# A change to a kernel

A Trainium2 kernel in raw Bass. Each change is traced through the code before it is run; then its result is given, and at the end why.

## The inputs

The reference program's inputs, by name, type and shape:

~~~text
x: float32 [6250, 128]
src: int32 [106250]
dst: int32 [106250]
edge_attr_64: float32 [106250, 64]
L0_gnn_W1: float32 [3, 128, 256]
L0_gnn_b1: float32 [3, 256]
L0_gnn_gamma: float32 [3, 256]
L0_gnn_beta: float32 [3, 256]
L0_gnn_W2: float32 [3, 256, 128]
L0_gnn_b2: float32 [3, 128]
L1_gnn_nw0: float32 [64, 128]
L1_gnn_ew0: float32 [64, 64]
L1_gnn_fnw0: float32 [128, 128]
L1_gnn_fnb0: float32 [128]
L1_gnn_few0: float32 [128, 128]
L1_gnn_feb0: float32 [128]
L1_gnn_g0: float32 [128]
L1_gnn_b0: float32 [128]
L1_gnn_nw1: float32 [64, 128]
L1_gnn_ew1: float32 [64, 128]
L1_gnn_fnw1: float32 [128, 128]
L1_gnn_fnb1: float32 [128]
L1_gnn_few1: float32 [128, 128]
L1_gnn_feb1: float32 [128]
L1_gnn_g1: float32 [128]
L1_gnn_b1: float32 [128]
L1_gnn_nw2: float32 [64, 128]
L1_gnn_ew2: float32 [64, 128]
L1_gnn_fnw2: float32 [128, 128]
L1_gnn_fnb2: float32 [128]
L1_gnn_few2: float32 [128, 128]
L1_gnn_feb2: float32 [128]
L1_gnn_g2: float32 [128]
L1_gnn_b2: float32 [128]
~~~

## The kernel

This version passes the check below. Parts that the changes do not touch are left out, as marked.

~~~python
from contextlib import ExitStack
import concourse.bass as bass
from concourse import mybir
F32, I32, BF16 = mybir.dt.float32, mybir.dt.int32, mybir.dt.bfloat16
U8, F8 = mybir.dt.uint8, mybir.dt.float8e4
ALU = mybir.AluOpType
ACT = mybir.ActivationFunctionType
AX = mybir.AxisListType.X
N, E, D, DE, HID, HALF = 6250, 106250, 128, 64, 256, 64
ROW = D + HALF
L = 3
P = 128
# ... lines 13 to 17 left out
GE = P * J
NG = -(-E // GE)
LAST = E - (NG - 1) * GE
W = P // 3
WW = 2 * W
# ... lines 23 to 25 left out
NPAIR, SLOTS = NG // 2, RING // 2
EPS_MSG, EPS = 1e-7, 1e-5
# ... lines 28 to 34 left out
CUT = 3250
PAIRS = 55
WHOLE = 5
SLOTS3 = 3
# ... lines 39 to 42 left out
BLOCKS = -(-N // P)
NR = P * BLOCKS
PITCH = 1024
SPAN = 8192
UNIT = 4
UNITS = -(-BLOCKS // UNIT)
REGIONS = [(0, [500, 500]), (1000, [500, 500]), (2000, [500, 500])]
STEP_BLOCKS = 2.75
def pairs_of(c):
    edges = 17 * CH * (c + 1)
    return min(PAIRS, -(-int(edges + 16 * (CH * (c + 1)) ** 0.5) // GE // 2) + 1)
def step_of(n):
    return max(0, int((n - 3) / STEP_BLOCKS))
def slot_of(i):
    return (i if i < WHOLE else i - WHOLE - 1) % SLOTS3
# ... lines 58 to 65 stand in the diff
    for r, (at, widths) in enumerate(REGIONS):
        for width in widths:
            chunks += 1
            for n in range(width // CH):
                jobs.append((step_of(BLOCKS * (r + 1) - 1) + 3, CUT + at + n * CH, chunks, False))
            at += width
    out, now = [], -1
    for ready, node, least, sparse in sorted(jobs):
        now = max(now + 1, ready)
# ... lines 75 to 84 left out
class At:
    def __init__(self, base, off):
        self.base, self.off = base, off
    def __sub__(self, lag):
        return At(self.base, self.off - lag)
    def inside(self, n):
        return self.base is not None or 0 <= self.off < n
    def times(self, m, c=0):
        return self.off * m + c if self.base is None else self.base * m + (self.off * m + c)
def pipeline(e, n, unroll, peel, tail, body):
    end = peel + (n - peel - 1) // unroll * unroll
    for i in range(peel):
        body(At(None, i))
    with e.Fori(peel, end, unroll) as base:
        base = e.bass.s_assert_within(base, peel, end - unroll,
                                      skip_runtime_bounds_check_because="the loop counts by its step")
        for u in range(unroll):
            body(At(base, u))
    for i in range(end, n + tail):
        body(At(None, i))
def wait(e, sem, i, m=1, c=None):
# ... lines 106 to 108 left out
def gnn_kernel(nc, a, out):
    with ExitStack() as ctx:
# ... lines 111 to 117 left out
        msg_table = dram("msg_table", [NR, D])
        adjacency = dram("adjacency", [4 * SPAN * PITCH, 1], U8)
        split_table = dram("split_table", [NR, 6 * D], BF16)
# ... lines 121 to 126 left out
        acc = sb("acc", [P, 2, 2 * NCH * D])
        second = acc[:, 1, :]
# ... lines 129 to 139 left out
        onehot = sb("onehot", [P, RING, J, P])
# ... lines 141 to 173 left out
        xmax = sb("xmax", [P, 2 * NCH])
        negc = sb("negc", [P, 1])
        flag = sb("flag", [1, 1], I32)
        params = sb("params", [P, 7 + 2 * HID])
# ... lines 178 to 203 left out
        def by_node(v):
# ... lines 205 to 211 left out
        def stores(e, S, names, n):
            for b, name in enumerate(names):
                e.wait_ge(S(name), 32 * len(range(b, n, len(names))))
        def by_sixteens(e, to, of, done, rows=TILE):
            split = rows // 16 * 16
            e.dma_start(to[0:split], of[0:split]).then_inc(done, 16)
            e.dma_start(to[split:rows], of[split:rows]).then_inc(done, 16)
# ... lines 219 to 224 left out
        TABLE = ["table0", "table1", "table2", "table3"]
# ... lines 226 to 245 left out
        def setup_dve(e, S, done):
# ... lines 247 to 261 left out
            for h in range(2):
                then(e.tensor_copy(small[0:GT, h:h + 1], row_f[h][:, 0:1]))
                e.tensor_scalar(relw[h], row_f[h], small[0:GT, h:h + 1], None, ALU.subtract).then_inc(S("relw"), 1)
# ... lines 265 to 314 left out
        def shift_rest(e, S):
# ... lines 316 to 318 left out
            e.tensor_scalar(negc[:, :], ps[3][:, 0:1], -1.0, None, ALU.mult).then_inc(S("shift"), 1)
            e.tensor_scalar(small[0:1, 10:11], small[0:1, 12:13], RANGE, small[0:1, 10:11], ALU.is_gt, ALU.max).then_inc(S("shift"), 1)
            e.wait_ge(S("shift"), 2)
            e.tensor_copy(flag[0:1, 0:1], small[0:1, 10:11]).then_inc(S("shift"), 1)
        SHIFT = "max_col max_row max_one max_all shift".split()
        def row_stats(e, S, rows, i, t=None):
# ... lines 325 to 366 left out
        def reached(e, sem, n):
            if n > 0:
                e.wait_ge(sem, n)
        flat_hot = onehot[:, :, :, :].rearrange("p s j w -> p (s j w)")
        hot = [flat_hot[:, b * 2 * J * WW:(b + 1) * 2 * J * WW].rearrange("p (t w) -> p t w", w=WW) for b in range(SLOTS)]
        hot_b = [flat_hot[:, b * 2 * J * WW:b * 2 * J * WW + J * WW].bitcast(BF16).rearrange("p (t w) -> p t w", w=WW) for b in range(SLOTS)]
        pair_rows = ring[:, :, :, :].rearrange("p (b k) j c -> p b (k j) c", k=2)
        flat_ring = ring[:, :, :, :].rearrange("p s j c -> p (s j c)")
        PARTS3 = 2 * J * 3 * D
        pair_parts = [flat_ring[:, b * PARTS3:(b + 1) * PARTS3].bitcast(BF16).rearrange("p (t x) -> p t x", x=6 * D) for b in range(SLOTS3)]
        def pair_onehot(e, i, columns, to_hot=hot):
            pairs = bass.ds(i.times(2), 2)
            to = rel[:, pairs, :].rearrange("p g j -> p (g j)").rearrange("p (j o) -> p j o", o=1).broadcast_to([P, 2 * J, WW])
            at = columns.rearrange("p (o w) -> p o w", o=1).broadcast_to([P, 2 * J, WW])
            return e.tensor_tensor(to_hot[i.off % SLOTS], to, at, ALU.is_equal)
        SCATTERS, EACH = 8, 4
        eaT = [work[:, b, :] for b in range(4)]
        er0 = [pair_rows[:, b, :, 2 * D:2 * D + HALF] for b in range(SLOTS)]
        er0T = [pair_rows[:, b, :, D:D + HALF] for b in range(SLOTS)]
        term_out = [spare[:, 2 * b:2 * b + 2, :] for b in range(2)]
        own = slice(NEAR, NEAR + COLS)
        def summed0(k):
# ... lines 389 to 396 stand in the diff
                    e.dma_start(eaT[i.off % 4].rearrange("p (g q) -> p g q", g=2),
                                a["edge_attr"][pair_of(i), :, :].rearrange("g p q -> p g q")).then_inc(S(f"ea{i.off % 4}"), 16)
                if (i - 3).inside(NPAIR):
                    k = i - 3
                    wait(e, S("term"), k, 2)
# ... lines 402 to 416 stand in the diff
        def scatters(e, S):
            e.wait_ge(S("zero_fill"), 16 * 2 * len(REGIONS))
            e.wait_ge(S("addresses"), 1)
            for i in range(COLS):
# ... lines 421 to 429 left out
        def attributes_act(e, S):
            def step(i):
                if (i - 2).inside(NPAIR):
                    k = i - 2
                    for t in range(2):
                        wait(e, S("few_e0"), k, 2, t + 1)
                        if t == 0:
# ... lines 437 to 443 stand in the diff
                    b = i.off % 4
                    wait(e, S(f"ea{b}"), i, 4, 16 - 4 * b)
                    wait(e, S("er"), i - 2)
                    for h in range(J):
# ... lines 448 to 452 left out
                if (i - 1).inside(NPAIR):
# ... lines 454 to 456 left out
                    wait(e, S("onehot"), k)
                    wait(e, S("er"), k)
                    for t in range(2 * J):
                        ins = e.matmul(summed0(k), er0[b][:, t, :], hot[b][:, t, :], start=(t == 0), stop=(t == 2 * J - 1))
                    ins.then_inc(S("sums"), 1)
                    wait(e, S("erT"), k)
                    wait(e, S("term"), k - 1, 2)
                    for t in range(2):
                        half = slice(t * HALF, (t + 1) * HALF)
                        e.matmul(ps[2 + t][:, :], few0_e[t][half, :], er0T[b][half, :, :], start=True, stop=True).then_inc(S("few_e0"), 1)
# ... lines 467 to 533 left out
        def attributes_dve(e, S):
            late = 2
            columns = ps[6][:, 0:WW]
            e.tensor_copy(columns, iota_w[:, :]).then_inc(S("worse"), 1)
# ... lines 538 to 541 left out
            def onehot_of(i):
                wait(e, S("sums"), i - SLOTS)
                pair_onehot(e, i, columns).then_inc(S("onehot"), 1)
            def step(i):
                if i.base is None and i.off == 0:
                    onehot_of(i)
                if i.inside(NPAIR):
                    b = i.off % SLOTS
                    wait(e, S("e0"), i)
                    wait(e, S("sums"), i - SLOTS)
                    e.tensor_scalar(er0[b], ps[4 + i.off % 2][:, :].rearrange("p (j c) -> p j c", c=HALF), 0.0, None,
                                    ALU.max).then_inc(S("er"), 1)
                    wait(e, S("e0T"), i)
                    wait(e, S("few_e0"), i - SLOTS, 2)
                    e.tensor_scalar(er0T[b], ps[7][:, :].rearrange("p (j c) -> p j c", c=HALF), 0.0, None,
                                    ALU.max).then_inc(S("erT"), 1)
                if i.base is not None or i.off + 1 < NPAIR:
                    onehot_of(i - -1)
                if (i - late).inside(NPAIR):
                    k = i - late
                    w = window_start(e, At(k.base, k.off), 2)
                    wait(e, S("sums"), k)
# ... lines 564 to 570 stand in the diff
            STEP = 4
            STEPS = -(-TILES // STEP)
            FIRST = 6
            hrow = [work[0:TILE, b, 0:STEP * D].rearrange("p (k d) -> p k d", k=STEP) for b in range(4)]
            table = msg_table[0:N, :].rearrange("(c p k) d -> p c (k d)", p=TILE, k=2)
            def tiles(i):
                return range(i * STEP, min((i + 1) * STEP, TILES))
            def sync(e, S):
# ... lines 579 to 605 left out
                if not again:
                    e.wait_ge(S("turn"), STEPS)
                    attributes_sync(e, S)
            def pool(e, S):
                setup_pool(e, S)
# ... lines 611 to 622 stand in the diff
                done = [0]
                e.wait_ge(S("const"), 6)
                e.wait_ge(S("zeros"), 3)
                if not again:
# ... lines 627 to 633 left out
                for k in range(5):
                    at = slice(k * PART, (k + 1) * PART)
                    e.tensor_reduce(xmax[0:TILE, at], x_rows[:, at, :], AX, ALU.max).then_inc(S("xmax"), 1)
                e.wait_ge(S("xmax"), 5)
                e.tensor_tensor(xmax[0:TILE, :], xmax[0:TILE, :], sc[0:TILE, :], ALU.mult).then_inc(S("xmax"), 1)
                e.wait_ge(S("xmax"), 6)
                e.tensor_tensor(xmax[0:TILE, :], xmax[0:TILE, :], sh[0:TILE, :], ALU.add).then_inc(S("xmax"), 1)
                e.wait_ge(S("xmax"), 7)
                e.memset(small[:, 11:12], 0.0).then_inc(S("xmax"), 1)
                e.wait_ge(S("xmax"), 8)
                e.tensor_reduce(small[0:TILE, 11:12], xmax[0:TILE, :], AX, ALU.max).then_inc(S("max_col"), 1)
# ... lines 645 to 649 left out
            def act(e, S):
                if not again:
# ... lines 652 to 660 left out
                    e.dma_start(msg_table[N:NR, :], Z0[0:NR - N, 0:D]).then_inc(S("rest_rows"), 16)
# ... lines 662 to 665 left out
                for i in range(STEPS + 2):
                    if i < STEPS:
                        if i >= 4:
                            e.wait_ge(S("turn"), i - 3)
                            e.wait_ge(S(TABLE[i % 4]), 32 * (i // 4))
# ... lines 671 to 680 left out
                    e.activation(in_order(xT[:, at:at + n]), by_node(ps[4 + k % 4][:, 0:n]), ACT.Copy).then_inc(S("xT"), 1)
                if not again:
                    attributes_act(e, S)
            def pe(e, S):
# ... lines 685 to 699 left out
                if not again:
                    e.wait_ge(S("xT"), STEPS)
                    bad_pe(e, S)
                    e.wait_ge(S("weights"), 16)
                    attributes_pe(e, S)
            names = ("zeros half_zero need near indices starts src weights vecs row_f rel relw rel_out const worst worst_row v x0 x1 x2 x3 x4 "
# ... lines 706 to 712 stand in the diff
        def node_general(who, e, S):
            if who == "dve":
                def step(i):
                    q = acc[:, 0, cols(i)]
                    e.reciprocal(q, acc[:, 0, cols(i)]).then_inc(S("quot"), 1)
                    wait(e, S("quot"), i, 3, 1)
                    e.tensor_tensor(q, q, acc[:, 1, cols(i)], ALU.mult).then_inc(S("quot"), 1)
# ... lines 720 to 726 left out
        def relay(sweeps):
            def part(who, e, S):
                before = 1
                if who == "dve":
                    e.sem_inc(S("baton"), 1)
                for turns in sweeps:
                    def lap(g):
                        for k, (owner, step) in enumerate(turns):
                            if owner == who:
                                e.wait_ge(S("baton"), g.times(len(turns), k + before))
                                begin(e, S)
                                step(e, S, g)
                                begin(e, S)
                                e.drain()
                                e.sem_inc(S("baton"), 1)
                    with e.Fori(0, NG - 1, 1) as base:
                        lap(At(base, 0))
                    lap(At(None, NG - 1))
                    before += len(turns) * NG
                e.wait_ge(S("baton"), before)
                e.drain()
# ... lines 748 to 750 left out
        def bias(l, k):
# ... lines 752 to 782 left out
        def few0_of(e, bank, t, e0T):
            to = bank[:, :].rearrange("p (h t a q) -> p t h a q", h=2, t=2, a=2)[:, t, :, :, :]
            return e.matmul(to, few0_e[t][:, :], e0T.rearrange("p (h a) q -> p h a q", a=2), start=True, stop=True)
        def edges_general(attr, term):
# ... lines 787 to 789 left out
            er = ring[:, 1, :, 2 * D:2 * D + HALF]
# ... lines 791 to 801 left out
            def sums(e, S, g):
# ... lines 803 to 817 left out
            def few_e0(e, S, g):
# ... lines 819 to 835 left out
            turned = [("sync", load_attr)]
# ... lines 837 to 843 left out
            def part(who, e, S):
                if who == "dve":
                    e.memset(greatest, 0.0)
                    e.memset(acc[:, 0, :], TINY)
                    e.memset(acc[:, 1, :], 0.0)
                    e.drain()
                passes(who, e, S)
                node_general(who, e, S)
            return part
        def edge_layers_general():
# ... lines 854 to 888 left out
            def sums(e, S, g):
# ... lines 890 to 915 left out
        def gathered(e, S, i):
            s = i.off % RING
            wait(e, S(f"gather_rows{s}"), i, 8, 64 - 8 * s + 64 * L * sum(slot_of(k) == s // 2 for k in range(PAIRS)))
        def first_indices(e, S):
            for g in range(RING):
                e.activation(idx_ring[:, g, :], src_idx[:, g, :], ACT.Copy).then_inc(S("idx"), 1)
        def next_indices(e, S, i):
            if i.base is not None or i.off + RING < NG:
                e.activation(idx_ring[:, i.off % RING, :].rearrange("p (o j) -> p o j", o=1),
                             src_idx[:, bass.ds(i.times(1, RING), 1), :], ACT.Copy).then_inc(S("idx"), 1)
        def make_onehot(e, i, onehot):
            g = bass.ds(i.times(1), 1)
            to = rel[:, g, :].rearrange("p o j -> p (o j)").rearrange("p (j o) -> p j o", o=1).broadcast_to([P, J, W])
            at = iota_w[:, 0:W].rearrange("p (o w) -> p o w", o=1).broadcast_to([P, J, W])
            return e.tensor_tensor(onehot[:, i.off % RING, :, 0:W], to, at, ALU.is_equal)
        def window_start(e, i, by=1):
# ... lines 932 to 937 stand in the diff
            columns = ps[7][:, 0:WW]
            by_node = [work[0:WW, b, 0:2 * D] for b in range(2)]
            over_window = window_all[:, :, :].rearrange("p s c -> p (s c)").bitcast(F32)
            aggr = [over_window[:, GE + b * WW:GE + (b + 1) * WW] for b in range(3)]
            behind = acc[:, 0, CUT + WW:2 * NCH * D]
            behind_ring = flat_ring[:, SLOTS3 * 2 * J * 320:RING * J * 320]
            PARTS, VALUES = 3 * UNIT * D, 2 * UNIT * D
            values = [work[:, 2 * b:2 * b + 2, :].rearrange("p k q -> p (k q)") for b in range(3)] + [behind_ring[:, PARTS:PARTS + VALUES]]
            values = [t.rearrange("p (n x) -> p n x", n=UNIT) for t in values]
            in_rows = [behind[:, PARTS + b * GE:PARTS + (b + 1) * GE] for b in range(2)] + [numerators[:, 0:GE], over_window[:, 0:GE]]
            in_rows = [t.rearrange("p (n x) -> p n x", n=UNIT) for t in in_rows]
            split = [second[:, b * PARTS:(b + 1) * PARTS] for b in range(4)] + [behind_ring[:, 0:PARTS], behind[:, 0:PARTS]]
            split = [t.bitcast(BF16).rearrange("p (n q x) -> p n q x", n=UNIT, q=3) for t in split]
            counts = [spare[:, 2 * b:2 * b + 2, :].rearrange("p k q -> p (k q)").bitcast(U8).rearrange("p (n d) -> p n d", n=UNIT) for b in range(2)]
            products = [numerators[:, 0:GE], over_window[:, 0:GE]]
            by_block = msg_table.rearrange("(p b) d -> p b d", b=BLOCKS)
            split_by_block = split_table.rearrange("(p b) x -> p b x", b=BLOCKS)
            ALL_BLOCKS = len(REGIONS) * BLOCKS
            ALL_UNITS = len(REGIONS) * UNITS
            def blocks_of(u):
                return min(UNIT, BLOCKS - u * UNIT)
            def made_in(u):
                return u if u < 2 else 2 + (u - 2) % 4
# ... lines 961 to 966 stand in the diff
            def jobs_of(i):
                return [(n, node, least, sparse) for n, (at, node, least, sparse) in enumerate(JOBS) if at == i]
            def hid(h, node):
                return xT_all[:, node:node + CH] if h else acc[:, 0, in_acc(node):in_acc(node) + CH]
# ... lines 971 to 977 left out
            def turned(k):
# ... lines 979 to 982 left out
            def half_landed(e, S, k, h):
                e.wait_ge(S(f"gather_rows{2 * slot_of(k) + h}"), 64 * landed(layer, k))
            def sync(e, S):
                def load_rows(u):
                    n = blocks_of(u)
                    reached(e, S("v_mul"), u - 3)
                    e.dma_start(in_rows[u % 4][:, 0:n, :], by_block[:, u * UNIT:u * UNIT + n, :]).then_inc(S(f"rows_in{u % 4}"), 16)
                def load_counts(j):
                    r, u = divmod(j, UNITS)
                    n = blocks_of(u)
                    reached(e, S("dense"), j - 1)
                    region = adjacency[r * SPAN * PITCH:r * SPAN * PITCH + NR * PITCH, :].rearrange("(p b d) o -> p b (d o)", b=BLOCKS, d=PITCH)
                    e.dma_start(counts[j % 2][:, 0:n, :], region[:, u * UNIT:u * UNIT + n, :]).then_inc(S(f"counts_in{j % 2}"), 16)
                def load_split(j):
# ... lines 997 to 1008 stand in the diff
                    load_rows(u)
                load_counts(1)
                e.dma_start(params[:, :], a["params"][layer, :, :]).then_inc(S("params"), 16)
                for u in range(4, 8):
                    load_rows(u)
                load_split(2)
                load_counts(2)
                for u in range(8, UNITS):
                    load_rows(u)
                for j in range(3, ALL_UNITS):
                    load_split(j)
                    load_counts(j)
# ... lines 1021 to 1031 stand in the diff
                    e.wait_ge(S(f"rows_in{u % 4}"), 16 * (u // 4 + 1))
                    reached(e, S("v_low"), u - 3)
                    e.activation(values[u % 4][:, 0:n, 0:D], in_rows[u % 4][:, 0:n, :], ACT.Exp, bias=negc[:, :]).then_inc(S("v_exp"), 1)
                def high_rows(u):
                    n = blocks_of(u)
                    e.wait_ge(S("v_mul"), u + 1)
                    if u >= 6:
                        e.wait_ge(S(f"split_out{made_in(u)}"), stored_units(u - 4))
                    e.activation(split[made_in(u)][:, 0:n, 0, :], values[u % 4][:, 0:n, :], ACT.Copy).then_inc(S("v_high"), 1)
                def mid_rows_of(u):
                    n = blocks_of(u)
                    e.wait_ge(S("v_left"), u + 1)
                    e.activation(split[made_in(u)][:, 0:n, 1, :], values[u % 4][:, 0:n, :], ACT.Copy).then_inc(S("v_mid"), 1)
                def store_split(u):
                    n = blocks_of(u)
                    e.wait_ge(S("v_low"), u + 1)
                    e.dma_start(split_by_block[:, u * UNIT:u * UNIT + n, :], split[made_in(u)][:, 0:n, :, :].rearrange("p n q x -> p n (q x)")
                                ).then_inc(S(f"split_out{made_in(u)}"), 16)
                def unit(u):
                    if u + 1 < UNITS:
                        exp_rows(u + 1)
                    if u < UNITS:
                        high_rows(u)
                    if 0 <= u - 1 < UNITS:
# ... lines 1056 to 1064 stand in the diff
                            e.wait_ge(S("dense"), UNITS * (r + 1))
                            reached(e, S("evacuated"), 2 * (r - 1) + c + 1)
# ... lines 1067 to 1073 stand in the diff
                    if i == 0:
                        e.activation(acc[:, 0, 0:CUT + WW], xT_all[:, 0:CUT + WW], ACT.Copy).then_inc(S("kept"), 1)
                    if i == PAIRS:
                        for n, node, least, sparse in jobs_of(i - 1):
                            raise ValueError("a job stands in the step of the last pair")
# ... lines 1079 to 1087 stand in the diff
                        for h in range(2):
                            ins = e.activation(hid(h, node), ps[6][:, h * 256:h * 256 + CH], ACT.Identity, bias=b1[:, h:h + 1])
                        ins.then_inc(S("hid"), 1)
                    if i == PAIRS:
                        hid_of_tail(e, S, TAIL[2])
# ... lines 1093 to 1113 left out
                        e.bn_stats(stat6[:, h, node // CH, :], hid(h, node)).then_inc(S("stats"), 1)
            def pe(e, S):
                def block(n):
                    r, b = divmod(n, BLOCKS)
                    u, k = divmod(b, UNIT)
# ... lines 1119 to 1127 stand in the diff
                        if b == 0 and r > 0:
                            e.wait_ge(S("divisor_kept"), 2 * (r - 1) + c + 1)
                            e.wait_ge(S("product_kept"), 2 * (r - 1) + c + 1)
                        moving = counts[j % 2][:, k, at:at + width].bitcast(F8)
                        for kind in range(2):
                            for q in range(3):
                                ins = e.matmul(ps[2 + 2 * c + kind][:, 0:width], split[j % 2][:, k, q, kind * D:(kind + 1) * D], moving,
                                               start=(b == q == 0), stop=(b == BLOCKS - 1 and q == 2))
                        at += width
                    if k == blocks_of(u) - 1:
# ... lines 1138 to 1145 stand in the diff
                    if i == PAIRS:
                        W1_of_tail(e, S, TAIL[0])
                        W1_of_tail(e, S, TAIL[1])
                    k = i - 1
                    if 0 <= k < PAIRS:
# ... lines 1151 to 1157 stand in the diff
                                    ins = e.matmul(turned(k)[:, kind, :], pair_rows[:, b, t, (1 - kind) * D:(2 - kind) * D],
                                                   hot[k % SLOTS][:, t, :], start=(t == 0), stop=(t == 2 * J - 1))
                        else:
                            for t in range(2 * J):
                                if t % J == 0:
                                    half_landed(e, S, k, t // J)
                                for q in range(3):
                                    ins = e.matmul(ps[k % 2][0:WW, 0:2 * D], hot_b[k % SLOTS][:, t, :],
                                                   pair_parts[b][:, t, q * 2 * D:(q + 1) * 2 * D], start=(t == q == 0),
                                                   stop=(t == 2 * J - 1 and q == 2))
                        ins.then_inc(S("sums"), 1)
# ... lines 1169 to 1171 left out
                    for n, node, least, sparse in jobs_of(i):
                        if n == 0:
                            e.wait_ge(S("params"), 16)
# ... lines 1175 to 1182 left out
            def dve(e, S):
# ... lines 1184 to 1186 left out
                e.tensor_copy(columns, iota_w[:, :]).then_inc(S("zero"), 1)
                def times_rows(u):
                    n = blocks_of(u)
                    e.wait_ge(S("v_exp"), u + 1)
                    e.scalar_tensor_tensor(out=values[u % 4][:, 0:n, D:2 * D], in0=in_rows[u % 4][:, 0:n, :], scalar=EPS_MSG,
                                           in1=values[u % 4][:, 0:n, 0:D], op0=ALU.add, op1=ALU.mult).then_inc(S("v_mul"), 1)
                def left_rows(u):
                    n = blocks_of(u)
                    e.wait_ge(S("v_high"), u + 1)
                    t = values[u % 4][:, 0:n, :]
                    e.tensor_tensor(t, t, split[made_in(u)][:, 0:n, 0, :], ALU.subtract).then_inc(S("v_left"), 1)
                def low_rows(u):
                    n = blocks_of(u)
                    e.wait_ge(S("v_mid"), u + 1)
                    e.tensor_tensor(split[made_in(u)][:, 0:n, 2, :], values[u % 4][:, 0:n, :], split[made_in(u)][:, 0:n, 1, :],
                                    ALU.subtract).then_inc(S("v_low"), 1)
                def unit(u):
                    if u + 1 < UNITS:
                        times_rows(u + 1)
                    if u < UNITS:
# ... lines 1207 to 1225 stand in the diff
                    e.wait_ge(S("acc"), k + 1)
                    e.reciprocal(aggr[k % 3], sums[b][:, 0, 0:WW]).then_inc(S("over"), 1)
                def divide(k):
                    b = k % SLOTS
                    e.wait_ge(S("over"), k + 1)
                    e.tensor_tensor(aggr[k % 3], aggr[k % 3], sums[b][:, 1, 0:WW], ALU.mult).then_inc(S("quot"), 1)
# ... lines 1232 to 1239 left out
                def dense_columns(r, c):
                    first = CUT + REGIONS[r][0] + sum(REGIONS[r][1][0:c])
                    width = REGIONS[r][1][c]
                    return acc[:, 0, in_acc(first):in_acc(first) + width], xT_all[:, first:first + width], width
                def keep_divisors(r):
                    for c in range(len(REGIONS[r][1])):
                        to, x, width = dense_columns(r, c)
                        e.wait_ge(S("dense"), UNITS * (r + 1))
                        e.tensor_scalar(to, ps[2 + 2 * c][:, 0:width], TINY, None, ALU.max).then_inc(S("divisor_kept"), 1)
                def quotients(r, c):
                    to, x, width = dense_columns(r, c)
                    n = 2 * r + c
                    e.wait_ge(S("divisor_kept"), n + 1)
                    e.reciprocal(to, to).then_inc(S("dense_over"), 1)
                    e.wait_ge(S("dense_over"), n + 1)
                    e.wait_ge(S("product_kept"), n + 1)
                    e.tensor_tensor(to, to, products[c][:, 0:width], ALU.mult).then_inc(S("dense_quot"), 1)
                    e.wait_ge(S("dense_quot"), n + 1)
                    e.tensor_tensor(to, to, x, ALU.add).then_inc(S("evacuated"), 1)
                onehot_of(0)
                for i in range(PAIRS + 3):
                    for r in evacuated(i):
# ... lines 1262 to 1268 stand in the diff
                        e.scalar_tensor_tensor(out=m, in0=m, scalar=EPS_MSG, in1=pair_rows[:, b, :, D:2 * D], op0=ALU.add,
                                               op1=ALU.mult).then_inc(S("mexp"), 1)
                    k = i - late
                    placing = 0 <= k < PAIRS
                    if placing:
                        add_up(k)
                    if i + 1 < PAIRS:
# ... lines 1276 to 1295 left out
            def general_sync(e, S):
                e.dma_start(params[:, :], a["params"][layer, :, :]).then_inc(S("params"), 16)
                edges_general(attr, term)("sync", e, S)
                e.wait_ge(S("params"), 16)
# ... lines 1300 to 1303 left out
        def nodes_phase(last, whole):
# ... lines 1305 to 1334 left out
            def dve(e, S):
# ... lines 1336 to 1377 left out
                def out_rows(i):
# ... lines 1379 to 1385 left out
                    if (i - 2).inside(NCH):
                        k = i - 2
                        wait(e, S("turn"), k)
                        wait(e, S(TABLE[k.off % 4]), k, 8, -8 * (k.off % 4))
# ... lines 1390 to 1402 left out
            def act(e, S):
# ... lines 1404 to 1411 left out
                def out_rows(i):
                    if i.inside(NCH):
                        wait(e, S("W2"), i - 4)
                        for h in range(2):
                            ins = e.activation(hr[i.off % 4][:, h, :], hid(h, i.off * CH), ACT.Relu,
                                               bias=sh[:, h:h + 1], scale=sc[:, h:h + 1])
# ... lines 1418 to 1463 left out
            def sync(e, S):
                if last:
# ... lines 1466 to 1471 left out
                    for c in range(0, NCH, 2):
                        to = min(c + 2, NCH)
                        e.wait_ge(S("rows"), to)
# ... lines 1475 to 1487 left out
        for layer in range(L):
# ... lines 1489 to 1494 left out
        def hidden_phase():
# ... lines 1496 to 1503 left out
            def pe(e, S):
                def step(i):
# ... lines 1506 to 1523 left out
                    if (i - 5).inside(NCH):
# ... lines 1525 to 1529 left out
                        for t in range(2):
                            nodes = slice(k.times(CH, t), k.times(CH, CH), 2)
                            to = ps[6 + k.off % 2][0:TILE, t * ROW:(t + 1) * ROW]
# ... lines 1533 to 1535 left out
                        ins.then_inc(S("by_node"), 1)
                for i in range(NCH + 5):
                    step(At(None, i))
            def act(e, S):
                row_roots(e, S)
                def step(i):
# ... lines 1542 to 1544 left out
                    if (i - 3).inside(NCH):
                        k = i - 3
                        wait(e, S("fnw0"), k)
                        e.activation(ps[4][:, 256:256 + CH], ps[4][:, 0:CH], ACT.Relu, bias=bias(0, 0)).then_inc(S("y"), 1)
# ... lines 1549 to 1552 left out
                    if (i - 7).inside(NCH):
# ... lines 1554 to 1558 left out
                        e.activation(parts[b][:, :, 0, :], hrow[b], ACT.Copy).then_inc(S("high"), 1)
                pipeline(e, NCH, 4, 12, 7, step)
            def dve(e, S):
                e.memset(zero, 0.0).then_inc(S("zero"), 1)
                e.tensor_tensor(odd_rel, odd_rel, steps_of_pairs, ALU.subtract).then_inc(S("by_group"), 1)
                row_scales(e, S)
                e.wait_ge(S("by_group"), 1)
                def step(i):
                    if (i - 4).inside(NCH):
                        k = i - 4
                        wait(e, S("y"), k)
                        wait(e, S("by_node"), k - 4)
                        e.tensor_scalar(x1[k.off % 4], ps[4][:, 256:256 + CH], bias(0, 2), bias(0, 3), ALU.mult, ALU.add).then_inc(S("x1"), 1)
                    if (i - 1).inside(NCH):
# ... lines 1573 to 1575 left out
                        e.tensor_copy(in_order(xc[k.off % 2]), by_node(ps[k.off % 2][:, 0:CH])).then_inc(S("xc"), 1)
# ... lines 1577 to 1580 left out
                    if (i - 6).inside(NCH):
                        k = i - 6
                        b = k.off % 4
                        wait(e, S("by_node"), k)
                        wait(e, S(TABLE[b]), k, 8, -8 * b)
# ... lines 1586 to 1589 left out
                    if (i - 8).inside(NCH):
# ... lines 1591 to 1593 left out
                        e.tensor_tensor(rest[k.off % 2], hrow[k.off % 4], parts[k.off % 4][:, :, 0, :], ALU.subtract).then_inc(S("rest"), 1)
                pipeline(e, NCH, 4, 12, 8, step)
            def pool(e, S):
                def step(i):
# ... lines 1598 to 1607 left out
                    e.tensor_tensor(parts[b][:, :, 2, :], rest[b % 2], parts[b][:, :, 1, :], ALU.subtract).then_inc(S("low"), 1)
# ... lines 1609 to 1636 left out
        def edge_layers_phase():
# ... lines 1638 to 1655 left out
            def part(c):
                return slice(c.times(31), c.times(31) + HC) if c.base is None else bass.ds(c.times(31), HC)
# ... lines 1658 to 1707 left out
            def pe(e, S):
                def step(i):
# ... lines 1710 to 1742 left out
                    if (i - 7).inside(NG):
# ... lines 1744 to 1747 left out
                        wait(e, S("onehot"), k)
# ... lines 1749 to 1752 left out
                        ins.then_inc(S("sums"), 1)
                    c = chunk(i, 3)
                    if c is not None:
                        wait(e, S("agg"), c, 2, 2 * DONE + 2)
                        wait(e, S("out"), c, 1, 0)
                        e.matmul(ps[4][:, 0:HC], lin["fnw1"][:, :], Z1[:, part(c)], start=True, stop=True).then_inc(S("fnw1"), RING)
# ... lines 1759 to 1986 left out
        def final_nodes_phase():
# ... lines 1988 to 2009 left out
            def pe(e, S):
                e.wait_ge(S("b2_cols"), 1)
                e.matmul(ps[7][0:TILE, 0:D], b2_cols, ident[:, :], start=True, stop=True).then_inc(S("b2_rows"), 1)
                for i in range(NCH + LAG + 5):
# ... lines 2014 to 2039 left out
                    if 0 <= k < NCH:
# ... lines 2041 to 2044 left out
                        for t in range(2):
                            to = ps[6 + k % 2][0:TILE, t * ROW:(t + 1) * ROW]
# ... lines 2047 to 2230 left out
            def S(name):
                if name.startswith(("gather", "lasting")):
                    name = name + "_again" if again else name
                    if name not in gather_sems:
                        gather_sems[name] = sem(name)
                    return gather_sems[name]
                return shared[turn][used.index(name)]
# ... lines 2238 to 2280 left out
def laid_out(x, np):
# ... lines 2282 to 2297 left out
    def turned(name, swap=False):
# ... lines 2299 to 2313 left out
    return dict(
# ... lines 2315 to 2321 left out
        params=np.concatenate([halves(x["L0_gnn_b1"]), halves(x["L0_gnn_gamma"]), halves(x["L0_gnn_beta"]),
# ... lines 2323 to 2338 left out
~~~

## The check

Each version is built for the chip and then run in the instruction-level simulator with its race detector on. The run must end, and the outputs must be finite and agree with the reference within bounds. A version can fail by a data race, a semaphore race, a deadlock, NaN or inf, wrong values, a read of memory that it has not written, or a refusal by the build. The simulator fills memory that was never written with NaN and refuses most reads of bytes that still belong to an earlier tile.

## Change 1, to the kernel above

~~~diff
--- before.py
+++ after.py
@@ -58,8 +58,8 @@
 def landed(layer, i):
     slot = slot_of(i)
     return layer * sum(slot_of(k) == slot for k in range(PAIRS)) + sum(slot_of(k) == slot for k in range(i + 1))
-def free_after(i):
-    return max(0, i - SLOTS3 + 1 if i != WHOLE + 1 else i - 1)
+def free_after(i, whole):
+    return max(0, i - SLOTS3 + 1 if i != whole + 1 else i - 1)
 def dense_jobs():
     jobs = [(pairs_of(c) + 3, c * CH, pairs_of(c), True) for c in range(CUT // CH)]
     chunks = 0
@@ -389,8 +389,67 @@
             return ps[k.off % 2][0:HALF, 0:WW]
         def pair_of(i):
             return bass.ds(i.times(2), 2)
+        PARTS0, VALUES0 = 3 * UNIT * D, 2 * UNIT * D
+        AHEAD = 3 * UNITS + 5
+        rows0 = [acc[:, 0, b * GE:(b + 1) * GE].rearrange("p (n x) -> p n x", n=UNIT) for b in range(4)]
+        values0 = [acc[:, 0, 4 * GE + b * VALUES0:4 * GE + (b + 1) * VALUES0].rearrange("p (n x) -> p n x", n=UNIT) for b in range(4)]
+        split0 = [second[:, b * PARTS0:(b + 1) * PARTS0].bitcast(BF16).rearrange("p (n q x) -> p n q x", n=UNIT, q=3) for b in range(2)]
+        rows_by_block = msg_table.rearrange("(p b) d -> p b d", b=BLOCKS)
+        parts_by_block = split_table.rearrange("(p b) x -> p b x", b=BLOCKS)
+        def unit_at(i, first):
+            u = (i.off - first) // 3
+            return u if i.base is None and (i.off - first) % 3 == 0 and 0 <= u < UNITS else None
+        def width_of(u):
+            return min(UNIT, BLOCKS - u * UNIT)
+        def load_rows0(e, S, u):
+            n = width_of(u)
+            reached(e, S("v_mul"), u - 3)
+            e.dma_start(rows0[u % 4][:, 0:n, :], rows_by_block[:, u * UNIT:u * UNIT + n, :]).then_inc(S(f"rows_in{u % 4}"), 16)
+        def exp_rows0(e, S, u):
+            n = width_of(u)
+            if u == 0:
+                e.wait_ge(S("shift"), 1)
+            e.wait_ge(S(f"rows_in{u % 4}"), 16 * (u // 4 + 1))
+            reached(e, S("v_low"), u - 3)
+            e.activation(values0[u % 4][:, 0:n, 0:D], rows0[u % 4][:, 0:n, :], ACT.Exp, bias=negc[:, :]).then_inc(S("v_exp"), 1)
+        def times_rows0(e, S, u):
+            n = width_of(u)
+            e.wait_ge(S("v_exp"), u + 1)
+            e.scalar_tensor_tensor(out=values0[u % 4][:, 0:n, D:2 * D], in0=rows0[u % 4][:, 0:n, :], scalar=EPS_MSG,
+                                   in1=values0[u % 4][:, 0:n, 0:D], op0=ALU.add, op1=ALU.mult).then_inc(S("v_mul"), 1)
+        def high_rows0(e, S, u):
+            n = width_of(u)
+            e.wait_ge(S("v_mul"), u + 1)
+            reached(e, S(f"split_out{u % 2}"), 16 * (u // 2))
+            e.activation(split0[u % 2][:, 0:n, 0, :], values0[u % 4][:, 0:n, :], ACT.Copy).then_inc(S("v_high"), 1)
+        def left_rows0(e, S, u):
+            n = width_of(u)
+            e.wait_ge(S("v_high"), u + 1)
+            t = values0[u % 4][:, 0:n, :]
+            e.tensor_tensor(t, t, split0[u % 2][:, 0:n, 0, :], ALU.subtract).then_inc(S("v_left"), 1)
+        def mid_rows0(e, S, u):
+            n = width_of(u)
+            e.wait_ge(S("v_left"), u + 1)
+            e.activation(split0[u % 2][:, 0:n, 1, :], values0[u % 4][:, 0:n, :], ACT.Copy).then_inc(S("v_mid"), 1)
+        def low_rows0(e, S, u):
+            n = width_of(u)
+            e.wait_ge(S("v_mid"), u + 1)
+            e.tensor_tensor(split0[u % 2][:, 0:n, 2, :], values0[u % 4][:, 0:n, :], split0[u % 2][:, 0:n, 1, :],
+                            ALU.subtract).then_inc(S("v_low"), 1)
+        def store_split0(e, S, u):
+            n = width_of(u)
+            e.wait_ge(S("v_low"), u + 1)
+            e.dma_start(parts_by_block[:, u * UNIT:u * UNIT + n, :], split0[u % 2][:, 0:n, :, :].rearrange("p n q x -> p n (q x)")
+                        ).then_inc(S(f"split_out{u % 2}"), 16)
+        def split_stored0(e, S):
+            for b in range(2):
+                e.wait_ge(S(f"split_out{b}"), 16 * len(range(b, UNITS, 2)))
         def attributes_sync(e, S):
+            e.wait_ge(S("xmax"), 5)
             def step(i):
+                u = unit_at(i, 0)
+                if u is not None:
+                    load_rows0(e, S, u)
                 if i.inside(NPAIR):
                     wait(e, S("e0T"), i - 4)
                     begin(e, S)
@@ -402,15 +461,15 @@
                     begin(e, S)
                     e.dma_start(e0_few[pair_of(k), :, :].rearrange("g p q -> p g q"), term_out[k.off % 2]
                                 ).then_inc(S(f"term_out{k.off % 2}"), 16)
-            pipeline(e, NPAIR, SLOTS, SLOTS, 3, step)
+            pipeline(e, NPAIR, SLOTS, AHEAD, 3, step)
             for b in range(2):
                 e.wait_ge(S(f"term_out{b}"), 16 * (NPAIR // 2))
-        def pair_gathers(e, S, i):
+        def pair_gathers(e, S, i, whole):
             b = slot_of(i)
             for h in range(2):
                 for j in range(J):
                     t = h * J + j
-                    to, table = (pair_rows[:, b, t, 0:D], msg_table) if i < WHOLE else (pair_parts[b][:, t, :], split_table)
+                    to, table = (pair_rows[:, b, t, 0:D], msg_table) if i < whole else (pair_parts[b][:, t, :], split_table)
                     e.indirect_dma_start(out=to, out_offset=None, in_=table,
                                          in_offset=bass.IndirectOffsetOnAxis(ap=src_idx[:, 2 * i + h, j:j + 1], axis=0)
                                          ).then_inc(S(f"gather_rows{2 * b + h}"), 16)
@@ -437,7 +496,11 @@
                             wait(e, S(f"term_out{k.off % 2}"), k, 8, -8 * (k.off % 2))
                         to = term_out[k.off % 2].rearrange("p g q -> p (g q)").rearrange("p (h t q) -> p t h q", t=2, q=P)[:, t, :, :]
                         e.activation(to, ps[2 + t][:, :].rearrange("p (h q) -> p h q", q=P), ACT.Copy).then_inc(S("term"), 1)
-            pipeline(e, NPAIR, SLOTS, SLOTS, 2, step)
+                for first, part in ((7, store_split0), (5, mid_rows0), (3, high_rows0), (1, exp_rows0)):
+                    u = unit_at(i, first)
+                    if u is not None:
+                        part(e, S, u)
+            pipeline(e, NPAIR, SLOTS, AHEAD + 3, 2, step)
         def attributes_pe(e, S):
             def step(i):
                 if i.inside(NPAIR):
@@ -564,7 +627,11 @@
                     wait(e, S("agg0"), k - 1)
                     to = Z0[0:HALF, bass.ds(w, WW)]
                     e.tensor_tensor(to, to, summed0(k), ALU.add).then_inc(S("agg0"), 1)
-            pipeline(e, NPAIR, SLOTS, SLOTS, late, step)
+                for first, part in ((6, low_rows0), (4, left_rows0), (2, times_rows0)):
+                    u = unit_at(i, first)
+                    if u is not None:
+                        part(e, S, u)
+            pipeline(e, NPAIR, SLOTS, AHEAD + 3, late, step)
         def setup_phase(again):
             TILES = 2 * NCH
             PART = TILES // 5
@@ -611,12 +678,13 @@
                 if again:
                     return
                 scatters(e, S)
-                stores(e, S, TABLE, STEPS)
                 e.wait_ge(S("src"), 16)
                 e.wait_ge(S("rel_out"), 32)
-                e.wait_ge(S("er"), 1)
+                split_stored0(e, S)
+                e.wait_ge(S("sums"), NPAIR)
+                e.wait_ge(S("few_e0"), 2 * NPAIR)
                 for i in range(SLOTS3):
-                    pair_gathers(e, S, i)
+                    pair_gathers(e, S, i, 0)
                 scattered(e, S)
             def dve(e, S):
                 e.memset(Z0[:, HALF_Z:NP], 0.0).then_inc(S("half_zero"), 1)
@@ -706,7 +774,8 @@
                      "xmax stats var root scale norm h turn xT").split() + TABLE + SHIFT
             if not again:
                 names += ("rest_rows zero_fill addresses hit counted bad bad_row worse issued e0 e0T er erT onehot sums agg0 "
-                          "few_e0 term ea0 ea1 ea2 ea3 term_out0 term_out1").split()
+                          "few_e0 term ea0 ea1 ea2 ea3 term_out0 term_out1 rows_in0 rows_in1 rows_in2 rows_in3 "
+                          "v_exp v_mul v_high v_left v_mid v_low split_out0 split_out1").split()
             return ("setup", names, dict(sync=sync, pool=pool, act=act, pe=pe, dve=dve))
         phases.append(setup_phase(False))
         general_phases.append(setup_phase(True))
@@ -932,6 +1001,8 @@
             return e.value_load(starts[0:1, bass.ds(i.times(by), 1)], min_val=0, max_val=N - 1)
         def edges_phase(layer):
             attr, term = layer == 0, layer == 1
+            ready = layer == 0
+            whole = 0 if ready else WHOLE
             late = 2
             sums = [flat_hot[:, SLOTS * 2 * J * WW + b * 4 * WW:SLOTS * 2 * J * WW + (b + 1) * 4 * WW].rearrange("p (k w) -> p k w", k=2)
                     for b in range(SLOTS)]
@@ -961,6 +1032,8 @@
             def stored_units(u):
                 return 16 * (1 if u < 2 else (u - 2) // 4 + 1)
             def units_at(i):
+                if ready:
+                    return []
                 return range(2 + 3 * i, 5 + 3 * i) if i < 3 else range(11, UNITS + 2) if i == 3 else []
             def evacuated(i):
                 return [r for r in range(len(REGIONS)) if step_of(BLOCKS * (r + 1) - 1) + 1 == i]
@@ -997,12 +1070,23 @@
                     r, u = divmod(j, UNITS)
                     n = blocks_of(u)
                     reached(e, S("dense"), j - 1)
-                    if j < 4:
+                    if not ready and j < 4:
                         e.wait_ge(S(f"split_out{j - 2}"), 16)
-                    if r == 0:
+                    if not ready and r == 0:
                         e.wait_ge(S(f"split_out{made_in(u)}"), stored_units(u))
                     e.dma_start(split[j % 2][:, 0:n, :, :].rearrange("p n q x -> p n (q x)"), split_by_block[:, u * UNIT:u * UNIT + n, :]
                                 ).then_inc(S(f"split_in{j % 2}"), 16)
+                if ready:
+                    load_split(0)
+                    load_counts(0)
+                    load_split(1)
+                    load_counts(1)
+                    e.dma_start(params[:, :], a["params"][layer, :, :]).then_inc(S("params"), 16)
+                    for j in range(2, ALL_UNITS):
+                        load_split(j)
+                        load_counts(j)
+                    e.wait_ge(S("params"), 16)
+                    return
                 load_rows(0)
                 load_counts(0)
                 for u in range(1, 4):
@@ -1021,11 +1105,11 @@
                 e.wait_ge(S("params"), 16)
             def pool(e, S):
                 for i in range(SLOTS3 if layer == 0 else 0, PAIRS):
-                    reached(e, S("sums"), free_after(i))
-                    if i == WHOLE:
+                    reached(e, S("sums"), free_after(i, whole))
+                    if not ready and i == WHOLE:
                         for b in range(6):
                             e.wait_ge(S(f"split_out{b}"), stored_units(max(u for u in range(UNITS) if made_in(u) == b)))
-                    pair_gathers(e, S, i)
+                    pair_gathers(e, S, i, whole)
             def act(e, S):
                 def exp_rows(u):
                     n = blocks_of(u)
@@ -1056,9 +1140,10 @@
                         mid_rows_of(u - 1)
                     if 0 <= u - 2:
                         store_split(u - 2)
-                exp_rows(0)
-                for u in range(2):
-                    unit(u)
+                if not ready:
+                    exp_rows(0)
+                    for u in range(2):
+                        unit(u)
                 for i in range(PAIRS + 3):
                     for r in evacuated(i):
                         for c, width in enumerate(REGIONS[r][1]):
@@ -1067,7 +1152,7 @@
                             e.activation(products[c][:, 0:width], ps[3 + 2 * c][:, 0:width], ACT.Copy).then_inc(S("product_kept"), 1)
                     for u in units_at(i):
                         unit(u)
-                    if i < WHOLE:
+                    if i < whole:
                         rows_landed(e, S, i)
                         e.activation(pair_rows[:, slot_of(i), :, D:2 * D], pair_rows[:, slot_of(i), :, 0:D], ACT.Exp, bias=negc[:, :]
                                      ).then_inc(S("exp"), 1)
@@ -1079,9 +1164,9 @@
                         hid_of_tail(e, S, TAIL[0])
                         hid_of_tail(e, S, TAIL[1])
                     k = i - 1
-                    if WHOLE <= k < PAIRS:
+                    if whole <= k < PAIRS:
                         e.wait_ge(S("sums"), k + 1)
-                        reached(e, S("turned"), k - WHOLE - 1)
+                        reached(e, S("turned"), k - whole - 1)
                         e.activation(by_node[k % 2], ps[k % 2][0:WW, 0:2 * D], ACT.Copy).then_inc(S("by_node"), 1)
                     for n, node, least, sparse in jobs_of(i - 1):
                         e.wait_ge(S("W1"), n + 1)
@@ -1119,9 +1204,11 @@
                     j = UNITS * r + u
                     if k == 0:
                         e.wait_ge(S(f"counts_in{j % 2}"), 16 * (j // 2 + 1))
-                        if j < 2:
+                        if ready:
+                            e.wait_ge(S(f"split_in{j % 2}"), 16 * (j // 2 + 1))
+                        elif j < 2:
                             e.wait_ge(S("v_low"), u + 1)
-                        if j >= 2:
+                        else:
                             e.wait_ge(S(f"split_in{j % 2}"), 16 * (j // 2))
                     at = 0
                     for c, width in enumerate(REGIONS[r][1]):
@@ -1138,8 +1225,8 @@
                         ins.then_inc(S("dense"), 1)
                 for i in range(PAIRS + 3):
                     k = i - 2
-                    if WHOLE <= k < PAIRS:
-                        e.wait_ge(S("by_node"), k - WHOLE + 1)
+                    if whole <= k < PAIRS:
+                        e.wait_ge(S("by_node"), k - whole + 1)
                         for kind in range(2):
                             ins = e.transpose(turned(k)[:, kind, :], by_node[k % 2][:, kind * D:(kind + 1) * D], ident[0:WW, 0:WW])
                         ins.then_inc(S("turned"), 1)
@@ -1151,7 +1238,7 @@
                         b = slot_of(k)
                         reached(e, S("acc"), k - 1)
                         e.wait_ge(S("onehot"), k + 1)
-                        if k < WHOLE:
+                        if k < whole:
                             e.wait_ge(S("mexp"), k + 1)
                             for kind in range(2):
                                 for t in range(2 * J):
@@ -1207,19 +1294,20 @@
                         left_rows(u)
                     if 0 <= u - 1 < UNITS:
                         low_rows(u - 1)
-                times_rows(0)
-                for u in range(2):
-                    unit(u)
+                if not ready:
+                    times_rows(0)
+                    for u in range(2):
+                        unit(u)
                 e.wait_ge(S("zero"), 2 * SLOTS + 1)
                 def onehot_of(i):
                     reached(e, S("sums"), i - SLOTS + 1)
-                    pair_onehot(e, At(None, i), columns, hot if i < WHOLE else hot_b).then_inc(S("onehot"), 1)
+                    pair_onehot(e, At(None, i), columns, hot if i < whole else hot_b).then_inc(S("onehot"), 1)
                 at_node = {}
                 def add_up(k):
                     b = k % SLOTS
                     by = e.value_load(shifts[0:1, k:k + 1], min_val=0, max_val=WW)
                     e.wait_ge(S("sums"), k + 1)
-                    reached(e, S("turned"), k - WHOLE + 1)
+                    reached(e, S("turned"), k - whole + 1)
                     reached(e, S("acc"), k)
                     e.tensor_tensor(sums[b][:, :, 0:WW], sums[b - 1][:, :, bass.ds(by, WW)], turned(k), ALU.add).then_inc(S("acc"), 1)
                     at_node["w"] = e.value_load(places[0:1, k:k + 1], min_val=0, max_val=CUT)
@@ -1262,7 +1350,7 @@
                         keep_divisors(r)
                     for u in units_at(i):
                         unit(u)
-                    if i < WHOLE:
+                    if i < whole:
                         b = slot_of(i)
                         e.wait_ge(S("exp"), i + 1)
                         m = pair_rows[:, b, :, 0:D]
~~~

### Trace

1. The diff, hunk by hunk.
   - `free_after` gains `whole`.
   - New unit helpers stage rows in `acc[:, 0]`, values in `acc[:, 0]` from 4*GE, and parts in `second`. Semaphores are rows_in0..3, v_*, split_out0..1.
   - `attributes_sync` waits xmax 5, loads units and peels AHEAD.
   - `pair_gathers` takes `whole`.
   - `attributes_act` adds four unit parts and peels AHEAD + 3. `attributes_dve` adds three and peels AHEAD + 3.
   - Setup pool drops the TABLE and er waits and adds split_out, sums and few_e0 waits. Its gathers now read split_table.
   - Names gain twelve semaphores.
   - `edges_phase` gets `ready`/`whole`. Layer 0 skips the unit work in sync, act, pe and dve, and shifts the by_node/turned counts.

2. Constants. BLOCKS = ceil(6250/128) = 49 and UNITS = ceil(49/4) = 13. `in_rows` cuts GE floats into UNIT pieces of D, so GE = 512 and J = 4. NG = ceil(106250/512) = 208, NPAIR = 104. In `gathered`, the wait grows 8 per group and a slot receives 64 per use, so RING = 8 and SLOTS = 4. AHEAD = 3*13 + 5 = 44.

3. New helper sizes. rows0 covers 4*512 = 2048 floats. values0 covers 2048 to 2048 + 4*1024 = 6144, within 2*NCH*D = 6400 (CH 250, NCH 25). split0 covers 2*1536 = 3072 floats of `second`. The sizes fit.

4. Unit schedule. Sync loads u at i = 3u; act exp is at 3u+1, high 3u+3, mid 3u+5, store 3u+7; dve times is at 3u+2, left 3u+4, low 3u+6. For u = 12 the last is 36 + 7 = 43, below both peels, so every unit is issued. Reuse: load 4 waits v_mul >= 1; exp 4 waits v_low >= 1; high 2 waits split_out0 >= 16, store 0 being issued at i = 7 on act's queue before high 2 at i = 9. For u = 0, load, exp, times, high, left, mid, low and store form a chain with no cycle.

5. Does the row load wait for the msg_table stores? The pool's `stores(e, S, TABLE, STEPS)` is gone. Sync waits turn >= STEPS and xmax >= 5, neither of which is a store completion. The Trainium skill's DMA page says that a DMA reading what an earlier one wrote must wait on the completion semaphore. Most of setup sync (lines 579 to 605) is left out and may hold these waits, so this stays undecided.

6. The peel of sync. `pipeline(e, NPAIR, SLOTS, AHEAD, 3, step)`: end = 44 + (104-44-1)//4*4 = 100. The bodies use `At(base, u)` with base 44, 48, ..., 96. `i.off % 4` is u % 4, and base % 4 = 0, so `eaT[i.off % 4]` is the true slot. k = i - 3 has off -3, parity 1, and the true k = 41 is odd. Aligned.

7. The peel of act and dve is AHEAD + 3 = 47. end = 47 + (104-47-1)//4*4 = 103; base = 47, 51, ..., 99. Is the static offset still congruent to the true index? 47 % 4 = 3, while `At(base, 0).off` = 0. Waits use `times`, which includes base, and so count the true index, except that act's wait on term_out takes its semaphore and its constant by `k.off % 2`. Buffers chosen by `i.off % SLOTS`, `i.off % 2` and `k.off % 2` do not. They are shifted for every loop trip.

8. Dve at true i = 47 (u = 0). `wait(e, S("e0"), i)` waits for the product of 47. Then `e.tensor_scalar(er0[b], ps[4 + i.off % 2]...` reads ps[4] and writes er0[0]. In the peeled trips the same expression read ps[4] for even i and ps[5] for odd i, so item 47 belongs to ps[5] and er0[3]. The PE pipeline is not in the diff: only the dve, act and sync calls change. Its own call is left out, but it served the old dve peel of SLOTS = 4, whose parity equals the true index. PE therefore puts item 47 in ps[5] and item 48 in ps[4].

9. Is PE's write of item 48 into ps[4] ordered after dve's read at 47? PE's gate is `wait(e, S("er"), i - 2)`: for i = 48 this is item 46, er >= 47, given by dve's step 46. PE also waits ea0 for the load of 48, which sync releases on e0T of 44. Neither depends on dve's step 47. In its step 47 PE has sums of 46, which needs er of 46 and onehot of 46, both earlier. Its few_e0 part waits erT of 46 and term of 45. Act makes term 45 after few_e0 of 45, with no dependence on dve's er at 47. So PE may write ps[4] while dve reads it: an unordered read and write in one bank. The Trainium skill's PSUM page says TensorE and VectorE on one bank and quadrant at once collide.

10. `summed0(k)` shows the same. At dve i = 47, k = 45 has off -2, so it reads ps[0]; item 45 was in ps[1]. PE's sums of 46 writes ps[0], waiting only on onehot 46 and er 46 in the quoted gates. Dve's add at 47 waits `sums` for k = 45 only. This is unordered again, and the value is the wrong item's.

11. The one-hot. At i = 47, `onehot_of(i - -1)` has off 1 and writes hot[1]; PE reads hot[0] for item 48, which still holds 44. That alone gives wrong values. er0[3] for item 47 still holds 43.

12. Act at i = 47: k = 45 has off -2 and writes term_out[0]. Its wait is 45*8 = 360 on term_out0, met at 368 by the store of k = 44. Sync stores item 45 from term_out[1]. Act's next trip, k = 46, writes term_out[1] after waiting term_out1 >= 46*8 - 8 = 360, that is 23 stores (odd items 1 to 45). That orders it after the store of 45, but the store sends stale data. Could these shifted waits hang? k = 100 at i = 102 waits term_out1 >= 792, and the odd stores through 99 give 800. They are met, so the run goes on.

13. Edge phase, layer 0. whole = 0: by_node k waits sums k+1 and turned k-1; PE's transpose waits by_node k+1; dve waits turned k+1. All start from k = 0 and are consistent. Pool gathers 0 to 2 in setup and 3 onwards in the phase; `free_after(3, 0)` = 1. `free_after(1, 0)` would be special, but i starts at 3. `slot_of` still uses WHOLE: i = 6 gives slot 0, and `free_after(6, 0)` = 4. Slots for 0..5 are 0,1,2,0,1,2 (5 maps to (5-6)%3 = 2), and 6 maps to 0, whose last user is 3, freed at sums 4. That closes. Split loads `j % 2` follow split_in counts 16*(j//2+1), with reuse on dense j-1. That closes.

14. Weighing. The misaligned peel of 47 against an unroll of 4 acts in setup, before any output. It gives wrong slots and also unordered accesses of ps[4] and ps[0] between PE and dve at the first loop trip. With the race detector on, the unordered access is met before the values are compared. The unseen TABLE wait in step 5, if missing, would be a race too. The forecast is a data race, with wrong values as the alternative.

Verdict before the run: it fails with a data race (chance of passing: 4 in 100).

### Result

The version failed with a semaphore race.

~~~text
SemaphoreRace: Activation (I-13026) waits for semaphore $163 phase0_sem62 >= 360, which can be met part-way through SP (I-470) (incremented it to 368): on hardware the wait may pass before all of it has landed.
~~~

## Trying a fix

Step 7 found the slip, and step 12 its sum: at Activation's trip i = 47, k = 45 selects term_out0 and waits 45*8 = 360, although even stores count in sixteens; SP's 23rd takes it from 352 to 368. Both peels of 47 must become multiples of four.

~~~diff
--- before.py
+++ after.py
@@ -501,5 +501,5 @@
                     if u is not None:
                         part(e, S, u)
-            pipeline(e, NPAIR, SLOTS, AHEAD + 3, 2, step)
+            pipeline(e, NPAIR, SLOTS, AHEAD, 2, step)
         def attributes_pe(e, S):
             def step(i):
@@ -632,5 +632,5 @@
                     if u is not None:
                         part(e, S, u)
-            pipeline(e, NPAIR, SLOTS, AHEAD + 3, late, step)
+            pipeline(e, NPAIR, SLOTS, AHEAD, late, step)
         def setup_phase(again):
             TILES = 2 * NCH
~~~

A peel of 44 is divisible by 4, so static slots match true items; k = 42 waits 336, exactly 21 even stores. The last unit part stands at step 43, so all parts are still issued, and the loop covers 44 to 99. No space is added. The main risk is a hidden fault: the row load may lack a wait for the msg_table stores, or the new layer 0 order may race. Passing is more likely than not. Chance of passing: 72 in 100.

The patched version passed the check.

The run confirms that two peels of `AHEAD` = 44 pass the check; a chip did not run the patched version. The patch cures the fault: offset and true item agree again modulo the slot counts, and every unit part is still issued. The try's sentence that both peels must be multiples of four asks too much of Activation's: its buffers alternate by two, so an even peel keeps them aligned, while Vector's go by `SLOTS` = 4. It gives up no part of the change. Neither hunk was tested alone, so the need for the Vector one rests on the slot arithmetic. The forecast's doubt about the row load guesses at left-out lines.

## Why change 1 failed

The deciding rule comes from the Trainium skill's DMA page: only the full 16 of a DMA's increment says that its data has landed, and an intermediate value does not tell which bytes have. With matching parity, item 45 would wait for term_out1 >= 352, which is 22 whole stores.

A chip would be harmed. Activation may overwrite `term_out[0]` while the store of 44 still reads it, and `SP` later stores item 45 from the other buffer. The earlier kernel peeled `SLOTS` = 4 and kept the parity.

The trace in hindsight. Step 12 went wrong. It computed "its wait is 45*8 = 360 on term_out0, met at 368 by the store of k = 44" and asked only whether the wait could hang. It never asked whether 360 is a multiple of 16; 360 = 22*16 + 8 would have shown the semaphore race before the run.

The same step says that 360 on term_out1 is "23 stores (odd items 1 to 45)" and orders the write after the store of 45. That is false: 22 stores give 352 and 23 give 368, so it too can pass part-way.

Step 14 expected a data race to be met first; the run stopped at the semaphore. Steps 7 to 11 had found the true root, the peel of 47. The PE and Vector overlaps that they derive were not reported by the run, and the patched version, with dve's peel also at `AHEAD`, does not have that misalignment. The pool's TABLE wait from step 5 is absent from the patched version as well, which the check accepted; whether a left-out line orders the row load stays unseen.

To carry over. When a peel count changes in a loop whose buffers and semaphores are picked by the unrolled offset, check that the peel and the unroll are multiples of every slot count by which the offset is taken. Then check that each wait on a DMA's semaphore counts whole DMAs, a multiple of 16 where each adds 16, and that these are the DMAs which must be over, not only that the count is reached.
